# A change to a kernel

A Trainium2 kernel in Tile. Each change is traced through the code before it is run; then its result is given, and at the end why.

## The inputs

From the reference program:

~~~python
kernel_name = 'mk_conv_preact_d4_conv_nhwc128_8b66a7'
~~~

The reference program's inputs, by name, type and shape:

~~~text
x: float32 [4, 128, 128, 128]
L0_conv_w_off: float32 [72, 128]
L0_conv_b_off: float32 [72]
L0_conv_w_def: float32 [128, 128, 3, 3]
L1_conv_W: float32 [9, 128, 128]
L2_conv_Wself: float32 [128, 128]
L2_conv_Wm: float32 [128, 128]
L2_conv_Wk: float32 [128, 128]
L3_conv_norm_g: float32 [128]
L3_conv_norm_b: float32 [128]
L3_conv_left_w: float32 [128, 128]
L3_conv_left_b: float32 [128]
L3_conv_right_w: float32 [128, 128]
L3_conv_right_b: float32 [128]
L3_conv_lgate_w: float32 [128, 128]
L3_conv_lgate_b: float32 [128]
L3_conv_rgate_w: float32 [128, 128]
L3_conv_rgate_b: float32 [128]
L3_conv_ogate_w: float32 [128, 128]
L3_conv_ogate_b: float32 [128]
L3_conv_onorm_g: float32 [128]
L3_conv_onorm_b: float32 [128]
L3_conv_to_out_w: float32 [128, 128]
L3_conv_to_out_b: float32 [128]
~~~

## The kernel

This version passes the check below. Parts that the changes do not touch are left out, as marked.

~~~python
from contextlib import ExitStack
from functools import partial
from itertools import chain
import concourse.bass as bass
import concourse.tile as tile
from concourse import mybir
from concourse.masks import make_identity
from concourse._compat import with_exitstack
F32 = mybir.dt.float32
I32 = mybir.dt.int32
BF16 = mybir.dt.bfloat16
AF = mybir.ActivationFunctionType
ALU = mybir.AluOpType
AX = mybir.AxisListType
PSUM = bass.MemoryType.PSUM
DRAM = bass.MemoryType.DRAM
P = 128
B = 4
S = 128
NG = 4
NK = 9
NL = NK * NG
CG = P // NG
GS = 4
NGN = P // GS
PADW = S + 2
GN_EPS = 1e-5
LN_EPS = 1e-5
TAPS = 9
NQ = 4
DQ = P // NQ
RY, RX = 3, 4
# ... lines 33 to 44 stand in the diff
    c = Consts()
    c.ident = pool.tile([P, P], F32, name="ident")
    make_identity(nc, c.ident)
    c.ones = pool.tile([P, P], F32, name="ones")
    nc.vector.memset(c.ones, 1.0)
    c.mean = pool.tile([P, P], F32, name="mean")
    nc.vector.memset(c.mean, 1.0 / P)
# ... lines 52 to 56 left out
    nc.gpsimd.affine_select(
        out=gview, in_=gview, pattern=[[-GS, NGN], [0, GS]], compare_op=ALU.is_ge,
        fill=0.0, base=0, channel_multiplier=1,
    )
    nc.gpsimd.affine_select(
        out=gview, in_=gview, pattern=[[GS, NGN], [0, GS]], compare_op=ALU.is_ge,
        fill=0.0, base=GS - 1, channel_multiplier=-1,
# ... lines 64 to 67 left out
def scale_shift(nc, c, pool, mean, var, tag):
    std = pool.tile([P, 1], F32, name=f"std_{tag}")
    nc.scalar.activation(std, var, AF.Sqrt, bias=c.eps)
# ... lines 71 to 73 left out
    nc.vector.tensor_scalar(t, mean, s, -1.0, ALU.mult, ALU.mult)
    return std, s, t
def gn_free(nc, c, work, keep, psum, stats, tag):
# ... lines 77 to 85 left out
    nc.vector.tensor_tensor(d, mcol, mean_bc, ALU.subtract)
    nc.vector.tensor_tensor(d, d, d, ALU.mult)
    nc.vector.tensor_tensor(d, d, mv[:, :, 1], ALU.add)
    wide = work.tile([P, 2, NGN, GS], F32, name="gf_wide")
    nc.vector.tensor_copy(wide[:, 0], mcol.unsqueeze(2).to_broadcast([P, NGN, GS]))
    nc.vector.tensor_copy(wide[:, 1], d.unsqueeze(2).to_broadcast([P, NGN, GS]))
# ... lines 92 to 100 left out
def gn_part(nc, c, work, keep, psum, stats, tag):
# ... lines 102 to 108 left out
    nc.vector.tensor_tensor(d, mv[:, 0:1], mean, ALU.subtract)
    nc.vector.tensor_tensor(d, d, d, ALU.mult)
# ... lines 111 to 116 left out
def gn_steps(nc, c, work, keep, psum, stats, tag, got):
# ... lines 118 to 130 left out
    nc.vector.tensor_tensor(d, mcol, mean_bc, ALU.subtract)
    nc.vector.tensor_tensor(d, d, d, ALU.mult)
    nc.vector.tensor_tensor(d, d, mv[:, :, 1], ALU.add)
    wide = work.tile([P, 2, NGN, GS], F32, name="gf_wide")
    nc.vector.tensor_copy(wide[:, 0], mcol.unsqueeze(2).to_broadcast([P, NGN, GS]))
    nc.vector.tensor_copy(wide[:, 1], d.unsqueeze(2).to_broadcast([P, NGN, GS]))
# ... lines 137 to 142 left out
        )
    yield
    mvp = work.tile([P, 2], F32, name="gf_mvp")
    nc.vector.tensor_copy(mvp, col)
    yield
    got.extend(scale_shift(nc, c, keep, mvp[:, 0:1], mvp[:, 1:2], tag))
    yield
# ... lines 150 to 156 stand in the diff
        ps_g = ctx.enter_context(tc.tile_pool(name="l0ps_g", bufs=1, space=PSUM))
        ps_t = ctx.enter_context(tc.tile_pool(name="l0ps_t", bufs=2, space=PSUM))
        ps_v = ctx.enter_context(tc.tile_pool(name="l0ps_v", bufs=2, space=PSUM))
        ps_c = ctx.enter_context(tc.tile_pool(name="l0ps_c", bufs=1, space=PSUM))
        woff = wp.tile([P, 2 * NL], F32, name="woff")
# ... lines 162 to 176 stand in the diff
            nc.vector.memset(mask, 1.0)
            nc.gpsimd.affine_select(
                out=mask, in_=mask, pattern=[[1, LANES]], compare_op=ALU.is_ge,
                fill=0.0, base=0, channel_multiplier=-NS,
            )
            nc.gpsimd.affine_select(
# ... lines 183 to 240 stand in the diff
                nc.scalar.dma_start(
                    t[0:NXB, 0:2].rearrange("x r s c -> x (r s c)"), zrow
                )
# ... lines 244 to 263 stand in the diff
        three = ctx.enter_context(tc.tile_pool(name="l0three", bufs=3))
# ... lines 265 to 271 stand in the diff
            for r in range(S // RC):
                for h in range(2):
                    xc = one.tile([P, RC, S // 2], F32, name="xhalf")
                    nc.sync.dma_start(
                        xc, x[b, :, r * RC : (r + 1) * RC, h * S // 2 : (h + 1) * S // 2]
                    )
                    for _ in range(4):
# ... lines 279 to 285 left out
        def count_at_once(b, stats):
            for r in range(S // RC):
                xc = three.tile([P, RC, S], F32, name="xc", tag="v")
                nc.sync.dma_start(xc, x[b, :, r * RC : (r + 1) * RC, :])
                for g in range(NGN):
                    nc.vector.bn_stats(stats[:, g, r, :], xc[:, :, g * GS : (g + 1) * GS])
        def scales_of(b, stats):
            got = []
            yield from gn_steps(nc, c, one, keep, ps_g, stats, "x", got)
            _, s, t = got
            across = ps_g.tile([2 * NL, 2, P], F32, name="st_ps", tag="gn_ps")
            for i, v in enumerate((s, t)):
                diag = one.tile([P, P], F32, name=f"diag_{i}")
                nc.vector.tensor_scalar(diag, c.ident, v, None, ALU.mult)
                nc.tensor.matmul(
                    across[:, i], lhsT=c.ones[:, 0 : 2 * NL], rhs=diag, start=True, stop=True
                )
            yield
            st = keep.tile([2 * NL, 2, P], F32, name="st")
            nc.vector.tensor_copy(st, across)
            koff = keep.tile([2 * NL, S], F32, name="koff")
            nc.vector.tensor_scalar(koff, st[:, 1], wsum, boff, ALU.mult, ALU.add)
# ... lines 308 to 348 stand in the diff
                yield
                off = one.tile([2 * NL, RO, S], F32, name="off")
                nc.vector.tensor_tensor(
                    off, po, st[:, 0].unsqueeze(1).to_broadcast([2 * NL, RO, S]), ALU.mult
                )
                nc.gpsimd.tensor_tensor(
# ... lines 355 to 369 stand in the diff
                            ranges[:, i, n : n + 1], flat, AX.X, (ALU.max, ALU.min)[i]
                        )
# ... lines 372 to 408 stand in the diff
            for g in range(NG):
                nc.sync.dma_start(
                    t[g * NS : (g + 1) * NS, :, g * CG : (g + 1) * CG],
                    tabs[b][0:NXB, RY * SX * j : RY * SX * j + NS, g * CG : (g + 1) * CG].rearrange(
                        "x l c -> l x c"
# ... lines 414 to 446 stand in the diff
                    start=True, stop=True,
                )
            return vp
# ... lines 450 to 464 stand in the diff
        def finish(b, y0, y1, pc, xr, stats):
            y = y0
            while y < y1:
                r = y % RC
                if r == 0:
                    chunk[b] = two.tile([P, RC, S], F32, name="x1c")
                n = min(RC - r, y1 - y)
                nc.vector.scalar_tensor_tensor(
                    chunk[b][:, r : r + n, :], pc[:, y - y0 : y - y0 + n, :], 0.0,
# ... lines 474 to 476 left out
                if y % RC == 0:
                    to_count.extend(
                        (stats[:, g, y // RC - 1, :], chunk[b][:, :, g * GS : (g + 1) * GS])
                        for g in range(NGN)
                    )
                    nc.sync.dma_start(x1[b, :, y - RC : y, :], chunk[b])
        def count(n):
            for _ in range(min(n, len(to_count))):
                nc.vector.bn_stats(*to_count.pop(0))
        def convolved(b, y0, y1, terms, stats, first, each):
            n = y1 - y0
            xr = one.tile([P, RY, S], F32, name="xres")
            nc.sync.dma_start(xr[:, 0:n], x[b, :, y0:y1, :])
            pc = ps_c.tile([P, RY, S], F32, name="conv_ps")
            todo = [(term, kx) for term in terms for kx in range(3)]
            for m, ((ky, at, v, k0, r0, r1), kx) in enumerate(todo):
# ... lines 493 to 499 stand in the diff
            yield
            finish(b, y0, y1, pc, xr, stats)
        def terms_of(j, before, now):
            if j == 0:
                return 0, 1, [(2, 0, now, 6, 2, 3), (1, 0, now, 3, 1, 2), (0, 0, now, 0, 0, 1)]
            return RY * j - 2, RY * j + 1, [
                (0, 0, before, 0, 1, 3), (1, 0, before, 3, 2, 3),
                (0, 2, now, 0, 0, 1), (2, 0, now, 6, 0, 3), (1, 1, now, 3, 0, 2),
            ]
        blocks = [(b, j) for b in range(B) for j in range(NYB)]
        norms = [None] * B
        ready = [0] * B
        beside = {"now": None, "norms": [], "rows": 0, "count": iter(())}
# ... lines 513 to 516 left out
        def counting(b):
            stats = one.tile([P, NGN, S // RC, 6], F32, name="stats0")
            yield from count_of(b, stats)
            beside["norms"].append(scales_of(b, stats))
        def step():
            if beside["now"] is None:
                b, y0 = divmod(beside["rows"], S)
                if beside["norms"]:
# ... lines 525 to 531 stand in the diff
                next(beside["now"])
            except StopIteration:
                beside["now"] = None
# ... lines 535 to 542 stand in the diff
        rows_in, spreads, tentss, ms = {}, {}, {}, {}
        made = [0, 0, 0]
# ... lines 545 to 561 stand in the diff
        def load_row(n):
# ... lines 563 to 569 stand in the diff
        for n in range(3):
            load_group(n)
        count_at_once(0, stats)
        for _ in scales_of(0, stats):
            pass
        load_row(0)
# ... lines 576 to 584 stand in the diff
            if n + 1 < len(blocks):
                pixel_tiles[n + 1] = load_pixels(*blocks[n + 1])
            pix = pixel_tiles.pop(n)
            m = ms.pop(n).rearrange("p k r c -> p (k r) c")
# ... lines 589 to 614 stand in the diff
                    next(beside["count"], None)
                elif b + 1 < B:
                    beside["count"] = counting(b + 1)
            for _ in convs:
                pass
            if j == 0:
                if b:
                    count(len(to_count))
                    beside["norms"].append(x1_norm(b - 1, stats))
                stats = one.tile([P, NGN, S // RC, 6], F32, name="stats1")
            if not end:
                convs = convolved(b, *terms_of(j, before, v), stats, 6 if j else 9, 2)
            else:
                keep_samples(*vps)
                vps = None
                ve = one.tile([P, 3, 1, PADW], F32, name="ve")
                vek = ve.rearrange("p k r c -> p (k r) c")
                for i in range(NG_X):
                    keep_samples(sample(me, pix, i, 3), vek, i, 3)
# ... lines 634 to 641 left out
        for _ in convs:
            pass
        count(len(to_count))
        beside["norms"].append(x1_norm(B - 1, stats))
        while step():
            pass
        ends = wp.tile([2 * NL, 2], F32, name="ends")
        nc.vector.tensor_reduce(ends[:, 0:1], ranges[:, 0], AX.X, ALU.max)
        nc.vector.tensor_reduce(ends[:, 1:2], ranges[:, 1], AX.X, ALU.min)
        most = wp.tile([2 * NL, 1], F32, name="most")
        nc.vector.scalar_tensor_tensor(most, ends[:, 1:2], -1.0, ends[:, 0:1], ALU.mult, ALU.max)
# ... lines 653 to 656 left out
        row = wp.tile([1, 1], F32, name="most_row")
        nc.vector.tensor_reduce(row, most_ps, AX.X, ALU.max)
        nc.vector.tensor_scalar(row, row, 1.0, None, ALU.is_gt)
        far = small.tile([1, 1], I32, name="far")
        nc.vector.tensor_copy(far, row)
        return norms, far
def deform_general(tc, c, norms, x, w_off, b_off, w_def, x1, imgs):
    nc = tc.nc
    RC = 16
    RB = 4
    YB = 8
    with ExitStack() as ctx:
        wp = ctx.enter_context(tc.tile_pool(name="l0w", bufs=1))
        keep = ctx.enter_context(tc.tile_pool(name="l0keep", bufs=2))
        one = ctx.enter_context(tc.tile_pool(name="l0one", bufs=1))
        two = ctx.enter_context(tc.tile_pool(name="l0two", bufs=2))
        three = ctx.enter_context(tc.tile_pool(name="l0three", bufs=3))
        ps_g = ctx.enter_context(tc.tile_pool(name="l0ps_g", bufs=1, space=PSUM))
        ps_i = ctx.enter_context(tc.tile_pool(name="l0ps_i", bufs=1, space=PSUM))
        ps_o = ctx.enter_context(tc.tile_pool(name="l0ps_o", bufs=1, space=PSUM))
        ps_t = ctx.enter_context(tc.tile_pool(name="l0ps_t", bufs=3, space=PSUM))
        ps_c = ctx.enter_context(tc.tile_pool(name="l0ps_c", bufs=2, space=PSUM))
        woff = wp.tile([P, 2 * NL], F32, name="woff")
        nc.scalar.dma_start(woff, w_off)
        wdef = wp.tile([P, NK, P], F32, name="wdef")
        nc.scalar.dma_start(wdef, w_def)
        base = wp.tile([P, 2, 3, 3, NG], F32, name="base")
        basei = wp.tile([P, 2, 3, 3, NG], I32, name="basei")
        nc.gpsimd.iota(
            basei[:, 0], pattern=[[1, 3], [0, 3], [0, NG]], base=0, channel_multiplier=0
        )
        nc.gpsimd.iota(
            basei[:, 1], pattern=[[0, 3], [1, 3], [0, NG]], base=0, channel_multiplier=1
        )
        nc.vector.tensor_copy(base, basei)
        base = base.rearrange("p d i j g -> p (d i j g)")
        boff = wp.tile([P, 2 * NL], F32, name="boff")
        nc.scalar.dma_start(boff, b_off.partition_broadcast(P))
        nc.vector.tensor_tensor(base, base, boff, ALU.add)
        rowi = wp.tile([P, S], I32, name="rowi")
        nc.gpsimd.iota(rowi, pattern=[[1, S]], base=0, channel_multiplier=0)
        row = wp.tile([P, S], F32, name="row")
        nc.vector.tensor_copy(row, rowi)
        groupi = wp.tile([P, NK, NG], I32, name="groupi")
        nc.gpsimd.iota(
            groupi, pattern=[[0, NK], [PADW, NG]], base=0, channel_multiplier=0
        )
        group = wp.tile([P, NK, NG], F32, name="group")
# ... lines 705 to 708 left out
        wsum = wp.tile([P, 2 * NL], F32, name="wsum")
        nc.vector.tensor_copy(wsum, wsum_ps)
        rim = wp.tile([104, 5, 3 * 2 * CG], F32, name="rim")
        nc.vector.memset(rim, 0.0)
        for img in imgs:
            edge = img.rearrange("(p r x) e -> p r (x e)", p=104, r=5)
            nc.scalar.dma_start(edge[:, :, 0 : 2 * CG], rim[:, :, 0 : 2 * CG])
            nc.scalar.dma_start(edge[:, :, (PADW * 2 - 3) * 2 * CG :], rim)
        def norm_and_table(b):
            stats = one.tile([P, NGN, S // RC, 6], F32, name="stats0")
            for r in range(S // RC):
                xc = two.tile([P, RC, S], F32, name="xstat")
                nc.sync.dma_start(xc, x[b, :, r * RC : (r + 1) * RC, :])
# ... lines 722 to 724 left out
            _, s, t = gn_free(nc, c, one, keep, ps_g, stats, "x")
            koff = keep.tile([P, 2 * NL], F32, name="koff")
            nc.vector.scalar_tensor_tensor(koff, wsum, t, base, ALU.mult, ALU.add)
            got[b] = (s, koff)
            yield
            table = imgs[b].rearrange("(y x) (k e) -> x y k e", x=PADW, k=2)
            def block():
                return three.tile([P, YB, NG, 2, CG], F32, name="pair")
            def put(tile_, y, n):
                src = tile_[:, 0:n].rearrange("p y g k e -> p (y g) (k e)")
                rows = slice(y * NG, (y + n) * NG)
                nc.sync.dma_start(table[1 : S + 1, rows, 0, :], src)
                nc.scalar.dma_start(table[0:S, rows, 1, :], src)
            now = block()
            nc.vector.memset(now[:, 0, :, 0, :], 0.0)
            for y0 in range(0, S, YB):
                xr = two.tile([P, YB, S], F32, name="xrows")
                nc.sync.dma_start(xr, x[b, :, y0 : y0 + YB, :])
                after = block()
                if y0 + YB == S:
                    nc.vector.memset(after[:, 0, :, 1, :], 0.0)
                    nc.vector.memset(after[:, 1], 0.0)
                for h in range(0, YB, 4):
                    pt = ps_i.tile([P, 4, NG, CG], F32, name="img_ps")
                    for i in range(4):
                        nc.tensor.transpose(
                            pt[:, i].rearrange("p g e -> p (g e)"), xr[:, h + i, :], c.ident
                        )
                    nc.scalar.activation(
                        now[:, h : h + 4, :, 1, :], pt, AF.Identity, bias=t, scale=s
                    )
                    n = min(4, YB - h - 1)
                    nc.scalar.activation(
                        now[:, h + 1 : h + 1 + n, :, 0, :], pt[:, 0:n], AF.Identity, bias=t, scale=s
                    )
                    if n < 4:
                        nc.scalar.activation(
                            after[:, 0, :, 0, :], pt[:, 3], AF.Identity, bias=t, scale=s
                        )
                put(now, y0, YB)
                now = after
# ... lines 766 to 768 left out
        def samples(b, y0, s, koff, xr):
# ... lines 770 to 774 left out
            nc.vector.scalar_tensor_tensor(
                pf, po, s, koff.unsqueeze(1).to_broadcast([P, RB, 2 * NL]), ALU.mult, ALU.add
            )
            nc.vector.tensor_tensor(
                p[:, :, 0, :], p[:, :, 0, :],
                row[:, y0 : y0 + RB].unsqueeze(2).to_broadcast([P, RB, NL]), ALU.add,
            )
            nc.vector.tensor_scalar(pf, pf, 0.0, float(S + 1), ALU.max, ALU.min)
            fi = two.tile([P, RB, 2, NL], I32, name="floori")
# ... lines 784 to 787 left out
            nc.vector.tensor_tensor(over, f, p, ALU.is_gt)
            nc.vector.tensor_tensor(f, f, over, ALU.subtract)
            fr = two.tile([P, 2, RB, 2, NL], F32, name="frac")
            nc.vector.tensor_tensor(fr[:, 1], p, f, ALU.subtract)
            nc.vector.tensor_scalar(fr[:, 0], fr[:, 1], -1.0, 1.0, ALU.mult, ALU.add)
            at = two.tile([P, RB, NL], F32, name="at")
            nc.vector.scalar_tensor_tensor(
                at, f[:, :, 0, :], float(NG * PADW), f[:, :, 1, :], ALU.mult, ALU.add
            )
            idx = two.tile([P, RB, NL], I32, name="idx")
            nc.vector.tensor_tensor(
                idx, at, group.unsqueeze(1).to_broadcast([P, RB, NL]), ALU.add
# ... lines 800 to 808 left out
        for _ in norm_and_table(0):
            pass
        for b in range(B):
# ... lines 812 to 814 left out
            for y0 in range(0, S, RB):
# ... lines 816 to 820 left out
                pc = ps_c.tile([P, RB, S], F32, name="conv_ps")
                for i in range(RB):
# ... lines 823 to 842 left out
                    for k in range(0, NK, 3):
                        pt = ps_t.tile([P, 3, S], F32, name="val_ps")
# ... lines 845 to 852 left out
                r0 = y0 % RC
# ... lines 854 to 869 left out
def scan_layer(tc, c, small, x1, w, norms, x2T):
    nc = tc.nc
    RB = 4
    PAD = TAPS // 2
    WP = S + 2 * PAD
    HB = B // 2
# ... lines 876 to 879 left out
    with ExitStack() as ctx:
        wp = ctx.enter_context(tc.tile_pool(name="l1w", bufs=1))
        two = ctx.enter_context(tc.tile_pool(name="l1two", bufs=2))
        three = ctx.enter_context(tc.tile_pool(name="l1three", bufs=3))
        ps_x = ctx.enter_context(tc.tile_pool(name="l1ps_x", bufs=4, space=PSUM))
        ps_c = ctx.enter_context(tc.tile_pool(name="l1ps_c", bufs=4, space=PSUM))
        wt = wp.tile([P, TAPS, P], F32, name="wconv")
        nc.scalar.dma_start(wt, w.rearrange("k i o -> i k o"))
        carry = [
            [wp.tile([P, HB, WP], F32, name=f"carry_{i}_{h}") for h in range(2)] for i in range(2)
# ... lines 890 to 893 left out
        def rows(y0):
# ... lines 895 to 910 left out
        ready = {0: turned(chunks[0], 0)}
        for y in range(S):
# ... lines 913 to 920 left out
            if y:
                for h in range(2):
                    pc = ps_c.tile([P, HB, S], F32, name="conv1_ps")
                    for k in range(TAPS):
                        nc.tensor.matmul(
                            pc, lhsT=wt[:, k, :], rhs=old[h][:, :, k : k + S],
# ... lines 927 to 941 left out
            if i == RB - 1:
# ... lines 943 to 949 left out
                part = two.tile([P, B, S], F32, name="part")
# ... lines 951 to 954 left out
def message_and_triangle(tc, c, x2T, counted, w2, w3, out):
# ... lines 956 to 961 left out
    with ExitStack() as ctx:
        wp = ctx.enter_context(tc.tile_pool(name="l3w", bufs=1))
# ... lines 964 to 987 left out
        with tc.tile_pool(name="l3prep", bufs=1) as prep, tc.tile_pool(
            name="l3ps_w", bufs=2, space=PSUM
        ) as ps_w:
# ... lines 991 to 1006 left out
            nc.vector.tensor_scalar(bwide, c.ones, bcol, None, ALU.mult)
            gained = prep.tile([P, NP_], F32, name="gained")
            nc.vector.tensor_scalar(gained, raw, gcol, None, ALU.mult)
# ... lines 1010 to 1024 left out
        one = ctx.enter_context(tc.tile_pool(name="l3one", bufs=1))
        two = ctx.enter_context(tc.tile_pool(name="l3two", bufs=2))
        ps_s = ctx.enter_context(tc.tile_pool(name="l3ps_s", bufs=2, space=PSUM))
        ps_a = ctx.enter_context(tc.tile_pool(name="l3ps_a", bufs=4, space=PSUM))
        ps_b = ctx.enter_context(tc.tile_pool(name="l3ps_b", bufs=2, space=PSUM))
        for b in range(B):
# ... lines 1031 to 1033 left out
            _, _, s2, t2 = gn_part(nc, c, two, two, ps_s, stats2[:, b], "x2")
            ws = one.tile([P, P], F32, name="ws")
            nc.vector.tensor_scalar(ws, wself, s2, None, ALU.mult)
            tsum = two.tile([P, 1], F32, name="tsum")
            nc.vector.tensor_scalar(tsum, t2, float(S), None, ALU.mult)
            msg = one.tile([P, 2, S], F32, name="msg")
            nc.vector.tensor_scalar(msg[:, 0], sum_w[:, b], s2, tsum, ALU.mult, ALU.add)
            nc.vector.tensor_scalar(msg[:, 1], sum_h[:, b], s2, tsum, ALU.mult, ALU.add)
            twide = one.tile([P, S], F32, name="twide")
            nc.vector.tensor_scalar(twide, c.ones, t2, None, ALU.mult)
# ... lines 1044 to 1063 left out
            for y0 in range(0, S, 16):
                nc.scalar.activation(
                    X[:, y0 : y0 + 16, :], X[:, y0 : y0 + 16, :], AF.Identity, bias=t3, scale=s3
                )
            back = one.tile([P, P], F32, name="back")
            nc.vector.tensor_scalar(back, c.ident, std3, None, ALU.mult)
            mwide = one.tile([P, P], F32, name="mwide")
            nc.vector.tensor_scalar(mwide, c.ones, m3, None, ALU.mult)
# ... lines 1072 to 1089 left out
            nc.scalar.activation(rstd, pv, AF.Sqrt, bias=c.eps)
            nc.vector.reciprocal(rstd, rstd)
            prod = []
            for q in range(NQ):
# ... lines 1094 to 1096 left out
                for j0 in range(0, S, 4):
# ... lines 1098 to 1103 left out
                    for j in range(4):
                        nc.vector.scalar_tensor_tensor(
                            pre[:, j], pp[:, j], rstd[:, j0 + j : j0 + j + 1], pbias[:, cols],
                            ALU.mult, ALU.add,
# ... lines 1108 to 1110 left out
                    nc.vector.tensor_tensor(
                        left[:, j0 : j0 + 4, :], pre[:, :, 0:DQ], sig[:, :, 0:DQ], ALU.mult
                    )
                    nc.gpsimd.tensor_tensor(
                        right[:, j0 : j0 + 4, :], pre[:, :, DQ : 2 * DQ], sig[:, :, DQ:], ALU.mult
                    )
                for d0 in range(0, DQ, 4):
                    pt = ps_b.tile([P, 4, S], F32, name="tri_ps", tag="ps_b")
                    for d in range(4):
                        nc.tensor.matmul(
                            pt[:, d], lhsT=right[:, :, d0 + d], rhs=left[:, :, d0 + d],
                            start=True, stop=True,
                        )
                    nc.scalar.copy(left[:, :, d0 : d0 + 4], pt.rearrange("p d j -> p j d"))
                prod.append(left)
            gcols = slice(NQ * 4 * DQ, NP_)
            for j0 in range(0, S, JB):
# ... lines 1128 to 1134 left out
                nc.vector.tensor_scalar(mu, mu, 1.0 / P, None, ALU.mult)
                cen = two.tile([P, JB, P], F32, name="cen")
                for q in range(NQ):
                    nc.vector.tensor_tensor(
                        cen[:, :, q * DQ : (q + 1) * DQ], prod[q][:, j0 : j0 + JB, :],
                        mu.unsqueeze(2).to_broadcast([P, JB, DQ]), ALU.subtract,
# ... lines 1141 to 1145 left out
                nc.scalar.activation(rs, rs, AF.Sqrt, bias=c.eps, scale=1.0 / P)
                nc.vector.reciprocal(rs, rs)
                gate = one.tile([P, JB, P], F32, name="gate")
                for h in range(0, JB, 4):
# ... lines 1150 to 1155 left out
                    for j in range(4):
                        jj = j0 + h + j
                        nc.vector.scalar_tensor_tensor(
                            gate[:, h + j], pg[:, j], rstd[:, jj : jj + 1], pbias[:, gcols],
                            ALU.mult, ALU.add,
                        )
                nc.scalar.activation(gate, gate, AF.Sigmoid)
                for j in range(JB):
                    nc.vector.scalar_tensor_tensor(
                        cen[:, j], cen[:, j], rs[:, j : j + 1], og, ALU.mult, ALU.mult
                    )
                nc.gpsimd.tensor_tensor(
                    cen, cen, ob.unsqueeze(1).to_broadcast([P, JB, P]), ALU.add
                )
                nc.vector.tensor_tensor(cen, cen, gate, ALU.mult)
                res = two.tile([P, JB, P], F32, name="res")
                for h in range(0, JB, 4):
                    pt = ps_b.tile([P, 4, P], F32, name="gT_ps", tag="ps_b")
                    for j in range(4):
                        nc.tensor.transpose(pt[:, j], cen[:, h + j], c.ident)
                    gT = two.tile([P, 4, P], F32, name="gT")
                    nc.scalar.copy(gT, pt)
# ... lines 1178 to 1183 left out
                    nc.vector.tensor_tensor(
                        res[:, h : h + 4], po, lastb.unsqueeze(1).to_broadcast([P, 4, P]), ALU.add
# ... lines 1186 to 1188 left out
def tile_preact_convs(ctx: ExitStack, tc: tile.TileContext, x, w_off, b_off, w_def, w_conv,
                      wself_T, wm_T, wk_T, *rest):
    nc = tc.nc
    *w3, out = rest
    cpool = ctx.enter_context(tc.tile_pool(name="consts", bufs=1))
    small = ctx.enter_context(tc.tile_pool(name="small", bufs=1))
    dram = ctx.enter_context(tc.tile_pool(name="dram", bufs=1, space=DRAM))
    c = make_consts(nc, cpool)
# ... lines 1197 to 1205 stand in the diff
    norms, far = deform_layer(tc, c, small, x, w_off, b_off, w_def, x1, tabs, offs)
    with tc.If(nc.values_load(far, min_val=0, max_val=1) > 0):
        deform_general(tc, c, norms, x, w_off, b_off, w_def, x1, imgs)
    counted = scan_layer(tc, c, small, x1, w_conv, norms, x2T)
    message_and_triangle(tc, c, x2T, counted, (wself_T, wm_T, wk_T), w3, out)
_L3 = ["norm_g", "norm_b", "left_w", "left_b", "right_w", "right_b", "lgate_w", "lgate_b",
       "rgate_w", "rgate_b", "ogate_w", "ogate_b", "onorm_g", "onorm_b", "to_out_w", "to_out_b"]
def kernel(**inputs):
# ... lines 1214 to 1219 left out
    laid = {
        "x": a["x"],
        "w_off": a["L0_conv_w_off"].reshape(NG, NK, 2, P).transpose(3, 2, 1, 0).reshape(P, 2 * NL),
        "b_off": a["L0_conv_b_off"].reshape(NG, NK, 2).transpose(2, 1, 0).reshape(1, 2 * NL),
        "w_def": a["L0_conv_w_def"].reshape(P, P, NK).transpose(1, 2, 0),
# ... lines 1225 to 1239 left out
    args.append(
        nc.dram_tensor("out_0_dram", (B, S, S, P), F32, kind="ExternalOutput").ap()
# ... lines 1242 to 1246 left out
~~~

## The check

Each version is built for the chip and then run in the instruction-level simulator with its race detector on. The run must end, and the outputs must be finite and agree with the reference within bounds. A version can fail by a data race, a semaphore race, a deadlock, NaN or inf, wrong values, a read of memory that it has not written, or a refusal by the build. The simulator fills memory that was never written with NaN and refuses most reads of bytes that still belong to an earlier tile. Tile gives a tile its slot at its first write; tiles of one tag take their slots in the order in which the code first writes them, while other ready work may be reordered; a deadlock over slots is found when the kernel is built.

## Change 1, to the kernel above

~~~diff
--- before.py
+++ after.py
@@ -33,12 +33,14 @@
 SY, SX = RY + 2, RX + 2
 NS = SY * SX
 LANES = NS * NG
-NXB = S // RX
-NG_X = NXB // 4
+NXB = S // RX + 1
+NG_X = S // RX // 4
 NYB = S // RY + 1
 NSPLIT = 3
-NPAR = (NK + 1) // 2
-OW = PADW + 2
+NPART = 2 * NSPLIT
+OW = S + 4
+OH = S + 6
+NROW = OH * OW
 class Consts:
     pass
 def make_consts(nc, pool):
@@ -150,7 +152,9 @@
 def deform_layer(tc, c, small, x, w_off, b_off, w_def, x1, tabs, offs):
     nc = tc.nc
     RC = 16
+    RP = 8
     RO = 4
+    NROWS = 1 + NG * NPART
     NB = RY * PADW
     with ExitStack() as ctx:
         wp = ctx.enter_context(tc.tile_pool(name="l0w", bufs=1))
@@ -162,15 +166,14 @@
         nc.scalar.dma_start(woff, w_off)
         boff = wp.tile([2 * NL, 1], F32, name="boff")
         nc.scalar.dma_start(boff, b_off.rearrange("o n -> n o"))
-        wneg = wp.tile([P, NK, P], F32, name="wneg")
-        nc.scalar.dma_start(wneg, w_def)
-        nc.vector.tensor_scalar(wneg, wneg, -1.0, None, ALU.mult)
+        wdef = wp.tile([P, NK, P], F32, name="wdef")
+        nc.scalar.dma_start(wdef, w_def)
         wsum_ps = ps_g.tile([2 * NL, 1], F32, name="wsum_ps", tag="gn_ps")
         nc.tensor.matmul(wsum_ps, lhsT=woff, rhs=c.ones[:, 0:1], start=True, stop=True)
         wsum = wp.tile([2 * NL, 1], F32, name="wsum")
         nc.vector.tensor_copy(wsum, wsum_ps)
         ranges = wp.tile([2 * NL, 2, B * S // RO], F32, name="ranges")
-        spread = wp.tile([P, LANES], BF16, name="spread")
+        spread = wp.tile([P, RX, P], BF16, name="spread")
         nc.vector.memset(spread, 0.0)
         with tc.tile_pool(name="l0prep", bufs=1) as prep:
             mask = prep.tile([NG, LANES], F32, name="mask")
@@ -183,58 +186,47 @@
                 out=mask, in_=mask, pattern=[[-1, LANES]], compare_op=ALU.is_ge,
                 fill=0.0, base=NS - 1, channel_multiplier=NS,
             )
-            mask16 = prep.tile([NG, LANES], BF16, name="mask16")
-            nc.vector.tensor_copy(mask16, mask)
-            ones16 = prep.tile([1, LANES], BF16, name="ones16")
-            nc.vector.memset(ones16, 1.0)
-            placei = prep.tile([1, 2, LANES], I32, name="placei")
-            nc.gpsimd.iota(
-                placei[:, 0], pattern=[[0, NG * SY], [-1, SX]], base=0, channel_multiplier=0
-            )
-            nc.gpsimd.iota(
-                placei[:, 1], pattern=[[0, NG], [-1, SY], [0, SX]], base=0, channel_multiplier=0
-            )
-            place16 = prep.tile([1, 2, LANES], BF16, name="place16")
-            nc.vector.tensor_copy(place16, placei)
+            mask = mask.rearrange("p (g y x) -> p g y x", y=SY, x=SX)
+            picks = prep.tile([NG, 2, 3, RX, LANES], BF16, name="picks")
+            nc.vector.memset(picks, 0.0)
+            for d in range(2):
+                for place in range(RX):
+                    for after, factors in ((-1, (-1, 1, 0)), (0, (1, -2, 1)), (1, (0, 1, 0))):
+                        at = place + 1 + after
+                        if at >= (SX, SY)[d]:
+                            continue
+                        for i, f in enumerate(factors):
+                            to = picks[:, d, i, place].rearrange(
+                                "p (g y x) -> p g y x", y=SY, x=SX
+                            )
+                            to, of = (
+                                (v[:, :, :, at] if d == 0 else v[:, :, at]) for v in (to, mask)
+                            )
+                            if i == 2 and f:
+                                nc.vector.memset(to, 1.0)
+                            elif f:
+                                nc.vector.tensor_scalar(to, of, float(f), None, ALU.mult)
             for q in range(4):
                 p0 = 32 * q
-                nc.sync.dma_start(spread[p0 : p0 + 1, :], ones16)
-                nc.sync.dma_start(spread[p0 + 1 : p0 + 2, :], place16[:, q // 2, :])
-                for n in range(NSPLIT):
-                    p1 = p0 + 2 + n * NG
-                    nc.sync.dma_start(spread[p1 : p1 + NG, :], mask16)
-            bx = prep.tile([P, OW], I32, name="bx")
-            nc.gpsimd.iota(
-                bx[:, 0:S], pattern=[[0, NXB], [1, RX]], base=1, channel_multiplier=0
-            )
-            nc.gpsimd.iota(bx[:, S:OW], pattern=[[1, OW - S]], base=RX + 1, channel_multiplier=0)
-            by = prep.tile([P, RY + 1], I32, name="by")
-            nc.gpsimd.iota(by, pattern=[[1, RY + 1]], base=1, channel_multiplier=0)
-            def moving(name, taps, rows, first):
+                nc.scalar.dma_start(
+                    spread[p0 : p0 + 1, :, 0:LANES], picks[0:1, q // 2, 2]
+                )
+                for n in range(NPART):
+                    p1 = p0 + 1 + n
+                    nc.scalar.dma_start(
+                        spread[p1 : p0 + NROWS : NPART, :, 0:LANES], picks[:, q // 2, n // NSPLIT]
+                    )
+            def moving(name, taps, rows):
                 t = wp.tile([P, taps, rows, OW], BF16, name=name)
                 nc.vector.memset(t, 0.0)
                 for q in range(4):
-                    p0 = 32 * q
-                    nc.vector.memset(t[p0 : p0 + 2], 1.0)
-                    if q < 2:
-                        nc.vector.tensor_copy(
-                            t[p0 : p0 + 1].rearrange("p k r c -> p (k r) c"),
-                            bx[p0 : p0 + 1].unsqueeze(1).to_broadcast([1, taps * rows, OW]),
-                        )
-                    else:
-                        for k in range(taps):
-                            nc.vector.tensor_copy(
-                                t[p0 : p0 + 1, k],
-                                by[p0 : p0 + 1, first : first + rows].unsqueeze(2).to_broadcast(
-                                    [1, rows, OW]
-                                ),
-                            )
+                    nc.vector.memset(t[32 * q : 32 * q + 1], 1.0)
                 return t
-            places = [moving(f"places_{i}", NPAR, RY, 0) for i in range(3)]
-            last = moving("places_last", 2, 1, RY)
+            parts_of = [moving(f"parts_of_{i}", 6, RY) for i in range(3)]
+            last = moving("parts_of_last", 2, 1)
             zrow = prep.tile([NXB, 2 * SX * P], F32, name="zrow")
             nc.vector.memset(zrow, 0.0)
-            zoff = prep.tile([NSPLIT * NG, 2 * OW], BF16, name="zoff")
+            zoff = prep.tile([NL * NSPLIT, 2, 4 * OW], BF16, name="zoff")
             nc.vector.memset(zoff, 0.0)
             for b in range(B):
                 t = tabs[b].rearrange("x (r s) c -> x r s c", s=SX)
@@ -244,20 +236,19 @@
                 nc.scalar.dma_start(
                     t[0:NXB, S + 2 : S + 3].rearrange("x r s c -> x (r s c)"), zrow[:, 0 : SX * P]
                 )
-                for r0 in range(0, S, NXB):
-                    nc.scalar.dma_start(
-                        t[0:1, 2 + r0 : 2 + r0 + NXB, 0:2].rearrange("x r s c -> (x r) (s c)"),
-                        zrow[:, 0 : 2 * P],
-                    )
-                for k in range(NK):
-                    ky = k // 3
-                    for d in range(2):
-                        o = offs[b][d, k % 2, :, k // 2]
-                        if ky < 2:
-                            n = 2 - ky
-                            nc.scalar.dma_start(o[:, (PADW - n) * OW :], zoff[:, 0 : n * OW])
-                        if ky > 0:
-                            nc.scalar.dma_start(o[:, 0 : ky * OW], zoff[:, 0 : ky * OW])
+                for r0 in range(0, S, NXB - 1):
+                    for xb, s0, n in ((0, 0, 2), (NXB - 1, 2, RX)):
+                        nc.scalar.dma_start(
+                            t[xb : xb + 1, 2 + r0 : 1 + r0 + NXB, s0 : s0 + n].rearrange(
+                                "x r s c -> (x r) (s c)"
+                            ),
+                            zrow[0 : NXB - 1, 0 : n * P],
+                        )
+                o = offs[b].rearrange("(p h) c -> p h c", p=NL * NSPLIT)
+                for h in range(2):
+                    o2 = o[:, 2 * h : 2 * h + 2]
+                    nc.scalar.dma_start(o2[:, :, 0 : 2 * OW], zoff[:, :, 0 : 2 * OW])
+                    nc.scalar.dma_start(o2[:, :, (S + 2) * OW :], zoff)
         keep = ctx.enter_context(tc.tile_pool(name="l0keep", bufs=2))
         one = ctx.enter_context(tc.tile_pool(name="l0one", bufs=1))
         two = ctx.enter_context(tc.tile_pool(name="l0two", bufs=2))
@@ -265,7 +256,7 @@
         pixels = [wp.tile([P, NXB, P], F32, name=f"pixels_{i}") for i in range(2)]
         for t in pixels:
             nc.vector.memset(t, 0.0)
-        parts = wp.tile([2 * NL, NSPLIT, RC * OW + 4], BF16, name="parts")
+        parts = wp.tile([2 * NL, NPART, RP, OW], BF16, name="parts")
         nc.vector.memset(parts, 0.0)
         scales = {}
         def count_of(b, stats):
@@ -308,41 +299,35 @@
             scales[b] = (s, t, st, koff)
             yield
         loaded = {}
-        to_store = []
         def load_group(n):
             if n not in loaded and n < B * S // RO:
                 b, y = n * RO // S, n * RO % S
                 loaded[n] = three.tile([P, RO, S], F32, name="xin")
                 nc.sync.dma_start(loaded[n], x[b, :, y : y + RO, :])
-        def store(n):
-            for _ in range(min(n, len(to_store))):
-                to_store.pop(0)()
         def prepared(b, y0):
             s, t, st, koff = scales[b]
             table = tabs[b].rearrange("x (r s) c -> x r s c", s=SX)
-            for h in range(0, RC, RO):
+            for h in range(0, RP, RO):
                 n = (b * S + y0 + h) // RO
                 load_group(n)
                 load_group(n + 1)
                 load_group(n + 2)
                 xc = loaded.pop(n)
-                if h % (2 * RO) == 0:
+                if h == 0:
                     rows = one.tile([P, 2 * RO, P], F32, name="rows")
                 pt = ps_g.tile([P, RO, P], F32, name="img_ps", tag="gn_ps")
                 for i in range(RO):
                     nc.tensor.transpose(pt[:, i], xc[:, i, :], c.ident)
                 yield
-                h0 = h % (2 * RO)
-                nc.scalar.activation(rows[:, h0 : h0 + RO], pt, AF.Identity, bias=t, scale=s)
-                if h0:
-                    r0 = 2 + y0 + h - RO
+                nc.scalar.activation(rows[:, h : h + RO], pt, AF.Identity, bias=t, scale=s)
+                if h + RO == RP:
                     for q in range(RX):
                         src = rows[q:S:RX]
-                        nc.sync.dma_start(table[0:NXB, r0 : r0 + 2 * RO, q + 2, :], src)
-                        if q >= 2:
-                            nc.sync.dma_start(
-                                table[1 : NXB + 1, r0 : r0 + 2 * RO, q - 2, :], src
-                            )
+                        for x0, at in ((0, q + 2), (1, q - 2)):
+                            if at >= 0:
+                                nc.sync.dma_start(
+                                    table[x0 : x0 + NXB - 1, 2 + y0 : 2 + y0 + RP, at, :], src
+                                )
                 yield
                 po = ps_g.tile([2 * NL, RO, S], F32, name="off_ps", tag="gn_ps")
                 nc.tensor.matmul(po, lhsT=woff, rhs=xc, start=True, stop=True)
@@ -355,15 +340,11 @@
                     off, off, koff.unsqueeze(1).to_broadcast([2 * NL, RO, S]), ALU.add
                 )
                 yield
-                if h == 0:
-                    store(len(to_store))
                 flat = off.rearrange("p r c -> p (r c)")
                 rest = one.tile([2 * NL, RO, S], F32, name="rest")
                 left = off
                 for i in range(NSPLIT):
-                    part = parts[:, i, h * OW : (h + RO) * OW].rearrange(
-                        "p (r c) -> p r c", c=OW
-                    )[:, :, 2 : S + 2]
+                    part = parts[:, i, h : h + RO, 2 : S + 2]
                     nc.scalar.copy(part, left)
                     if i < 2:
                         nc.vector.tensor_reduce(
@@ -372,37 +353,40 @@
                     if i + 1 < NSPLIT:
                         nc.gpsimd.tensor_tensor(rest, left, part, ALU.subtract)
                         left = rest
+                    nc.vector.scalar_tensor_tensor(
+                        parts[:, NSPLIT + i, h : h + RO, 2 : S + 2], off, 0.0, part,
+                        ALU.is_gt, ALU.mult,
+                    )
                     yield
-            def store_tap(k, d):
-                ky, kx = k // 3 - 1, k % 3 - 1
-                r0 = (y0 + ky + 1) * OW
-                p0 = d * NL + k * NG
-                nc.sync.dma_start(
-                    offs[b][d, k % 2, :, k // 2, r0 : r0 + RC * OW].rearrange(
-                        "(n g) c -> g n c", g=NG
-                    ),
-                    parts[p0 : p0 + NG, :, 1 - kx : 1 - kx + RC * OW],
-                )
-                if (k, d) == (NK - 1, 1):
-                    ready[b] = y0 + RC
-            to_store.extend(partial(store_tap, k, d) for k in range(NK) for d in range(2))
-        def load_places(b, j):
-            t = places[(b * NYB + j) % 3]
-            for q in range(4):
-                n = NPAR - q % 2
-                nc.sync.dma_start(
-                    t[32 * q + 2 : 32 * q + 2 + NSPLIT * NG, 0:n].rearrange("p k r c -> p k (r c)"),
-                    offs[b][1 - q // 2, q % 2, :, 0:n, j * RY * OW : (j + 1) * RY * OW],
-                )
-            if j + 1 == NYB:
-                for q in range(4):
-                    n = 2 - q % 2
+            at = (y0 + 2) * OW
+            nc.sync.dma_start(
+                offs[b].rearrange("(l n) c -> l n c", n=NPART)[:, :, at : at + RP * OW],
+                parts.rearrange("l n r c -> l n (r c)"),
+            )
+            ready[b] = y0 + RP
+        def load_parts(t, b, j, rows, taps):
+            for d in range(2):
+                for kx in range(3):
+                    p0 = 64 * (1 - d) + 32 * (kx // 2) + 1
+                    k0 = kx % 2 * len(taps)
+                    first = ((d * 3 + taps[0]) * 3 + kx) * NG * NPART
                     nc.sync.dma_start(
-                        last[32 * q + 2 : 32 * q + 2 + NSPLIT * NG, 0:n].rearrange(
+                        t[p0 : p0 + NROWS - 1, k0 : k0 + len(taps)].rearrange(
                             "p k r c -> p k (r c)"
                         ),
-                        offs[b][1 - q // 2, q % 2, :, 3 : 3 + n, (PADW - 1) * OW :],
-                    )
+                        bass.AP(
+                            offs[b].tensor,
+                            offs[b].offset
+                            + first * NROW + (RY * j + 2 - taps[0]) * OW + 2 - kx,
+                            [[NROW, NROWS - 1], [3 * NG * NPART * NROW - OW, len(taps)],
+                             [1, rows * OW]],
+                        ),
+                    )
+        def load_offsets(b, j):
+            t = parts_of[(b * NYB + j) % 3]
+            load_parts(t, b, j, RY, (0, 1, 2))
+            if j + 1 == NYB:
+                load_parts(last, b, NYB, 1, (2,))
             return t
         def load_pixels(b, j):
             t = pixels[(b * NYB + j) % 2]
@@ -414,33 +398,36 @@
                     ),
                 )
             return t
-        def spread_offsets(par, src, k, rows):
+        def spread_offsets(src, kx, slot, rows, first):
             tp = ps_t.tile([P, 2, 512], F32, name="t_ps")
             n = rows * PADW
-            for d in range(2):
-                p0 = 64 * d + 32 * par
+            for i in range(RX):
+                p0 = 32 * (kx // 2)
                 nc.tensor.matmul(
-                    tp[0:LANES, d, 0:n].rearrange("p (r c) -> p r c", c=PADW),
-                    lhsT=spread[p0 : p0 + 14, :],
-                    rhs=src[p0 : p0 + 14, k, :, 0:PADW], start=True, stop=True,
-                )
+                    tp[:, 0, 0:n].rearrange("p (r c) -> p r c", c=PADW)[:, :, i:PADW:RX],
+                    lhsT=spread[p0 : p0 + NROWS, i, :],
+                    rhs=src[p0 : p0 + NROWS, slot, :, i:PADW:RX], start=True, stop=True,
+                )
+                if i < rows:
+                    p0 += 64
+                    nc.tensor.matmul(
+                        tp[:, 1, i * PADW : (i + 1) * PADW],
+                        lhsT=spread[p0 : p0 + NROWS, first + i, :],
+                        rhs=src[p0 : p0 + NROWS, slot, i, 0:PADW], start=True, stop=True,
+                    )
             return tp, n
         def tents(tp, n):
-            d = three.tile([LANES, 2, NB], F32, name="dist")
-            nc.scalar.activation(d[:, :, 0:n], tp[0:LANES, :, 0:n], AF.Abs)
-            nc.scalar.activation(d[:, 0, 0:n], d[:, 0, 0:n], AF.Relu, bias=1.0, scale=-1.0)
-            return d, n
-        def product(m, d, n, engine):
-            nc.vector.tensor_scalar(
-                d[:, 1, 0:n], d[:, 1, 0:n], 1.0, 1.0, ALU.min, ALU.subtract
-            )
-            engine.tensor_tensor(m, d[:, 1, 0:n], d[:, 0, 0:n], ALU.mult)
+            tent = three.tile([LANES, NB], F32, name="tent")
+            nc.scalar.copy(tent[:, 0:n], tp[0:LANES, 0, 0:n])
+            return tp, tent, n
+        def product(m, tp, tent, n):
+            nc.vector.tensor_tensor(m, tp[0:LANES, 1, 0:n], tent[:, 0:n], ALU.mult)
         def sample(m, pix, i, rows):
             n = rows * RX
             vp = ps_v.tile([P, 4 * n + 2 * rows], F32, name="v_ps")
-            for h in range(4):
+            for h in range(4 if i + 1 < NG_X else 5):
                 xb = 4 * i + h
-                w = RX + 2 if xb + 1 == NXB else RX
+                w = RX if h < 4 else 2
                 nc.tensor.matmul(
                     vp[:, h * n : h * n + rows * w].rearrange("p (k c) -> p k c", c=w),
                     lhsT=pix[0:LANES, xb, :], rhs=m[:, :, RX * xb : RX * xb + w],
@@ -450,15 +437,15 @@
         def keep_samples(vp, v, i, rows):
             n = rows * RX
             c0 = 4 * RX * i
-            full = 4 if i + 1 < NG_X else 3
-            nc.vector.tensor_copy(
-                v[:, :, c0 : c0 + full * RX].rearrange("p k (h c) -> p k h c", c=RX),
-                vp[:, 0 : full * n].rearrange("p (h k c) -> p k h c", h=full, c=RX),
-            )
-            if full < 4:
+            to = v[:, :, c0 : c0 + 4 * RX].rearrange("p k (h c) -> p k h c", c=RX)
+            of = vp[:, 0 : 4 * n].rearrange("p (h k c) -> p k h c", h=4, c=RX)
+            if i % 2:
+                nc.scalar.copy(to, of)
+            else:
+                nc.vector.tensor_copy(to, of)
+            if i + 1 == NG_X:
                 nc.vector.tensor_copy(
-                    v[:, :, c0 + full * RX :],
-                    vp[:, full * n :].rearrange("p (k c) -> p k c", c=RX + 2),
+                    v[:, :, c0 + 4 * RX :], vp[:, 4 * n :].rearrange("p (k c) -> p k c", c=2)
                 )
         chunk = {}
         to_count = []
@@ -493,7 +480,7 @@
                 if m >= first and (m - first) % each == 0:
                     yield
                 nc.tensor.matmul(
-                    pc[:, at : at + r1 - r0, :], lhsT=wneg[:, 3 * ky + kx, :],
+                    pc[:, at : at + r1 - r0, :], lhsT=wdef[:, 3 * ky + kx, :],
                     rhs=v[:, k0 + kx, r0:r1, kx : kx + S],
                     start=m == 0, stop=m + 1 == len(todo),
                 )
@@ -525,7 +512,7 @@
                     beside["now"] = beside["norms"].pop(0)
                 elif b < B and b in scales:
                     beside["now"] = prepared(b, y0)
-                    beside["rows"] += RC
+                    beside["rows"] += RP
                 else:
                     return False
             try:
@@ -535,8 +522,7 @@
             return True
         def need(b, row):
             while ready[b] <= min(row, S - 1):
-                store(len(to_store))
-                if ready[b] <= min(row, S - 1) and not step():
+                if not step():
                     next(beside["count"], None)
         DONE = [1, 2, 3, 5, 6, 7, 8, 9]
         assert len(DONE) == NG_X
@@ -545,17 +531,15 @@
         def advance(stage, upto):
             while made[stage] < min(upto, NK * len(blocks)):
                 n, k = divmod(made[stage], NK)
+                ky, kx = divmod(k, 3)
                 if stage == 0:
-                    spreads[n, k] = spread_offsets(k % 2, rows_in[n], k // 2, RY)
+                    spreads[n, k] = spread_offsets(rows_in[n], kx, kx % 2 * 3 + ky, RY, 0)
                 elif stage == 1:
                     tentss[n, k] = tents(*spreads.pop((n, k)))
                 else:
                     if k == 0:
                         ms[n] = two.tile([LANES, NK, RY, PADW], F32, name="m")
-                    product(
-                        ms[n][:, k].rearrange("p r c -> p (r c)"), *tentss.pop((n, k)),
-                        nc.gpsimd if k % 2 else nc.vector,
-                    )
+                    product(ms[n][:, k].rearrange("p r c -> p (r c)"), *tentss.pop((n, k)))
                 made[stage] += 1
         def target(unit):
             return NK * (unit // NG_X + 1) + DONE[unit % NG_X]
@@ -563,7 +547,7 @@
             if n < len(blocks):
                 b, j = blocks[n]
                 need(b, RY * j + 2)
-                rows_in[n] = load_places(b, j)
+                rows_in[n] = load_offsets(b, j)
         order = {getattr(mybir.EngineType, e) for e in ("PE", "Activation", "DVE", "Pool", "SP")}
         ctx.enter_context(tc.manual_schedule(engines=order))
         stats = one.tile([P, NGN, S // RC, 6], F32, name="stats0")
@@ -576,9 +560,9 @@
         load_row(1)
         pixel_tiles = {0: load_pixels(*blocks[0])}
         for k in range(NK + 2):
+            advance(2, k - 1)
             advance(0, k + 1)
             advance(1, k)
-            advance(2, k - 1)
         vps, before, convs, stats = None, None, iter(()), None
         for n, (b, j) in enumerate(blocks):
             load_row(n + 2)
@@ -589,26 +573,20 @@
             end = j + 1 == NYB
             if end:
                 me = one.tile([LANES, 3, PADW], F32, name="me")
-                ends = [None] * 3
             v = three.tile([P, NK, RY, PADW], F32, name="v")
             vk = v.rearrange("p k r c -> p (k r) c")
             for i in range(NG_X):
                 unit = n * NG_X + i
                 if vps is not None:
                     keep_samples(*vps)
-                advance(0, target(unit + 2))
                 next(convs, None)
+                advance(2, target(unit))
+                if end and i < 3:
+                    product(me[:, i, :], *tents(*spread_offsets(last, i, i % 2, 1, RY)))
                 vps = sample(m, pix, i, NK * RY), vk, i, NK * RY
                 advance(1, target(unit + 1))
-                advance(2, target(unit))
-                if end and i < 6:
-                    kx = i // 2
-                    if i % 2 == 0:
-                        ends[kx] = spread_offsets(kx % 2, last, kx // 2, 1)
-                    else:
-                        product(me[:, kx, :], *tents(*ends[kx]), nc.vector)
+                advance(0, target(unit + 2))
                 count(6)
-                store(3)
                 for _ in range(2 if ready[b] < min(S, RY * j + 26) else 1):
                     step()
                 if not (j == 0 and i == 0):
@@ -1197,9 +1175,9 @@
     imgs = [
         dram.tile([PADW * NG * PADW, 4 * CG], F32, name=f"img_{b}") for b in range(B)
     ]
-    tabs = [dram.tile([NXB + 1, (S + 3) * SX, P], F32, name=f"tab_{b}") for b in range(B)]
+    tabs = [dram.tile([NXB, (S + 3) * SX, P], F32, name=f"tab_{b}") for b in range(B)]
     offs = [
-        dram.tile([2, 2, NSPLIT * NG, NPAR, PADW * OW], BF16, name=f"off_{b}") for b in range(B)
+        dram.tile([2 * NL * NPART, NROW], BF16, name=f"off_{b}") for b in range(B)
     ]
     x1 = dram.tile([B, S, S, S], F32, name="x1")
     x2T = dram.tile([B, P, S, S], F32, name="x2T")
~~~

### Trace

1. The diff, hunk by hunk.
 - Constants: NXB 32 to 33, NG_X stays 8, NPART 6, OW 132, OH 134, NROW = OH*OW; NPAR is gone.
 - `deform_layer` head: RP = 8 and NROWS = 25. `wneg` becomes `wdef`, and `spread` becomes [P, RX, P].
 - Prep: `picks` replaces mask16/ones16/place16. The `parts_of` tiles replace `places`. `zoff` is [108, 2, 528], with new zero writes to `tabs` and `offs`.
 - `parts` becomes [72, 6, 8, 132].
 - `prepared` works on 8 rows, adds products of `off` > 0, and stores with one DMA in place of `to_store`.
 - `load_parts`/`load_offsets` use a hand-built AP on `offs`.
 - `spread_offsets` makes several matmuls per `t_ps`. `tents` copies half 0 only, and `product` now reads `tp` half 1.
 - `sample`/`keep_samples`: a fifth matmul for the last 2 columns, and copies split over two engines.
 - Conv weight sign; `beside["rows"] += RP`; `need` loses `store`.
 - `advance` and unit loop: stage order is 2, 1, 0, and the edge row `last` runs for i < 3.
 - DRAM shapes of `tabs` and `offs`.

2. Shapes. RY, RX = 3, 4, so NB = 390, NYB = 43, SY = 5, SX = 6, LANES = 120. NG_X = 128//4//4 = 8 agrees with `len(DONE)` = 8. `vp` has 4*108 + 54 = 486 fp32, one bank. PSUM banks: ps_g 1, ps_t 2 x 2 = 4, ps_v 2, ps_c 1, which is 8. The space closes only with `ps_t` at bufs=2, a line the diff leaves alone.

3. SBUF. `parts` was 3*(16*132+4)*2 = 12696 B and is 6*8*132*2 = 12672 B. `parts_of` is 6*3*132*2 = 4752 B against 3960 B, three times. `pixels` grows 512 B each. The old `dist` took 3*3120 B and `tent` takes 3*1560 B. Growth is small or negative.

4. `picks` and `spread`. Does any slice run out? For d = 1, place = 3, after = 1, `at` = 5 meets SY = 5 and `continue` takes it; for d = 0 the largest `at` is 5 < 6. `spread[p1 : p0 + NROWS : NPART]` with n = 0 gives rows 1, 7, 13, 19, and n = 5 gives 6, 12, 18, 24: four rows, matching the NG = 4 partitions of `picks`. Row p0 takes `picks[0:1, q // 2, 2]`. The step is in dim 0 of a DMA. `spread` is zeroed first, so columns 120 to 127 are written too. Closed.

5. `offs`. 2*NL*NPART = 432 rows = 108*4, so `"(p h) c -> p h c"` holds. The tail `(S + 2) * OW :` has 4*132 elements, as `zoff` has. Interior stores cover rows y0+2 to y0+9, up to row 129; zeros cover 0, 1 and 130 to 133. Columns 0, 1, 130, 131 come from `parts`, which is zeroed. For taps (0,1,2), row start RY*j + 2 - ky + 1 unit of column shift 2 - kx: ky = 0, j = 42 starts at row 128 and spans 3 rows, to 130, plus a shift into 131. In bounds. The middle step 3*4*6*NROW - OW lowers the start one row per ky, matching `2 - taps[0]`. Partition rows: 24 from p0 + 1, inside NROWS. Closed.

6. `tabs`. The zero loop for `(NXB - 1, 2, RX)` fills slots 2 to 5 of block 32. Data goes to blocks 0 to 31 at q+2 and blocks 1 to 32 at q-2. Block 0 slots 0, 1 are zeroed. Every slot has a writer.

7. `spread_offsets` writes. Half 0 columns i:130:4 for i = 0..3 cover 0 to 129. Half 1 rows i < 3 cover 390 columns. For `last`, rows = 1 and first = 3, so `first + i` = 3 only, legal in RX = 4. Each `start=True` clears the bits of its bank, but nothing accumulates there, so data stays, as the Trainium skill's PSUM page says that only bits are cleared. Closed.

8. Lifetime of `t_ps`. Before, `tents` read both halves into `dist` and the PSUM tile was finished at stage 1. Now `tents` returns `tp` and `product` reads `tp[0:LANES, 1, 0:n]`, so a slot is held from stage 0 to stage 2. Question: do more than two tiles have to be alive at once?

9. Prologue by hand: `advance(2, k - 1)`, then `advance(0, k + 1)`. The difference is 2 and the products come first. At k = 10 made = [11, 10, 9]. Fits two slots.

10. Steady units, counting from the next block's first tap, with DONE = 1,2,3,5,6,7,8,9. At i = 0 products reach 1, tents 2, spreads 3. At i = 1 products reach 2, tents 3, spreads 5. Spreads 3 and 4 are issued with 2 alive: spread 4 needs the slot of tile 2, whose product comes at i = 2. Is that already a cycle? Product 2 needs tent 2, which `advance(1, ...)` issued before, and `keep_samples` at i = 2 needs a `sample` issued before spread 4. A wait on a later DVE instruction need not be a cycle. What lies between on DVE includes `count(6)` and the `step()` calls; two steps may put the `po` matmul on PE behind spread 4 and its `off` read on DVE ahead of product 2. That would be a cycle, possible but dependent on the phase of `prepared`. Left open.

11. The end block, j = 42, say n = 42, b = 0, with a next block present so the cap `NK * len(blocks)` does not bind. At i = 2: `advance(2, target(unit))` brings products to 3, so products 0, 1, 2 are issued. Spreads stand at 5 from i = 1, so tiles 3 and 4 have been first written and not yet multiplied. They hold both `ps_t` slots.

12. Next line: `if end and i < 3: product(me[:, i, :], *tents(*spread_offsets(last, i, i % 2, 1, RY)))`. Its `t_ps` is a third tile of the tag. It needs the release of tile 3 or 4, that is product 3 or product 4. Both are issued at i = 3, by `advance(2, ...)` to 5.

13. Can product 3 run first? On DVE it stands after the `me` product, and `tc.manual_schedule(engines=order)` names DVE, PE and Activation. The `me` product needs its `tents`, which needs the blocked spread. Moreover tents stand at 3: tent 3 is issued by `advance(1, target(unit + 1))`, after the edge row's tent. Even with free reordering, the tag `tent` is first written in code order, so tent 3 follows the edge tent. The chain is: edge spread, slot, product 3, tent 3, edge tent, edge spread. It closes on itself.

14. For i = 0 in the same block: spreads 2, products 1, one tile alive plus the edge row's, which fits. For i = 1: spreads 3, products 2, again one alive. Only i = 2 breaks, because DONE jumps from 3 to 5.

15. The old code at that place: `ends[kx] = spread_offsets(...)` needed only stage 1 of earlier tiles, and `advance(1, target(unit + 1))` ran before it. The reordering alone closes the cycle; the longer hold only adds product 3 to the chain.

16. Remaining places. `keep_samples` for i = 7 reads 54 values at `4 * n`, written by h = 4 with w = 2. `need` loops on `step()` and `next`, and `ready[b]` now moves at the end of `prepared`. Neither produces an earlier refusal in the printed lines.

17. Weighing: the cycle of steps 11 to 13 is certain on every schedule and is found over slots at build; the one in step 10 is possible and of the same kind. Data values never get to matter. The forecast is a deadlock over the two `t_ps` slots.

Verdict before the run: it deadlocks (chance of passing: 5 in 100).

### Result

The version deadlocked.

~~~text
DeadlockException: Deadlock detected!
Tile t_ps_954 (needed by I-955, InstMatmult from kernel.py::406) is waiting for a slot of tag 't_ps' (without tag= or offset=, a tile's tag is its name) of pool 'l0ps_t' (bufs=2); all of that tag's slots are held by t_ps_920, t_ps_946.
Tile xin_1018 (needed by I-1019, InstDMACopy from kernel.py::306) is waiting for a slot of tag 'xin' (without tag= or offset=, a tile's tag is its name) of pool 'l0three' (bufs=3); all of that tag's slots are held by xin_844, xin_869, xin_928.
If the tiles on a line above must be live at the same time, raise bufs= for their tag or give some of them another tag.
  line 1221, in kernel: with _tile.TileContext(nc) as tc:
~~~

## Trying a fix

Step 10 holds: t_ps_920 is its tile 2, t_ps_946 spread 3, t_ps_954 spread 4, whose first matmul is I-955. The line for xin_1018 follows from PE standing still. Steps 11 to 13 give the edge row's cycle, so both places need the older product issued first.

~~~diff
--- before.py
+++ after.py
@@ -531,4 +531,7 @@
         def advance(stage, upto):
             while made[stage] < min(upto, NK * len(blocks)):
+                if stage == 0:
+                    advance(1, made[0] - 1)
+                    advance(2, made[0] - 1)
                 n, k = divmod(made[stage], NK)
                 ky, kx = divmod(k, 3)
@@ -583,4 +586,6 @@
                 advance(2, target(unit))
                 if end and i < 3:
+                    advance(1, made[0] - 1)
+                    advance(2, made[0] - 1)
                     product(me[:, i, :], *tents(*spread_offsets(last, i, i % 2, 1, RY)))
                 vps = sample(m, pix, i, NK * RY), vk, i, NK * RY
~~~

Before each spread at most one earlier tile still lacks its product, the edge row's included, so every slot release precedes its waiter in program order. Products come at most one tap earlier, and the first tap of the next block does not move, so two m tiles suffice. PSUM and SBUF totals stay. The remaining risk is a fault that the build refusal hid, in the new offset layout, the interleaved PSUM writes or the values; that seems moderate. Chance of passing: 82 in 100.

The patched version passed the check.

The run confirms that both circles are gone for the build and the simulator; the patched version was not run on a chip. It cures the fault and keeps the two-stage hold of `t_ps`. In every block that has a next block, product 2 now stands before spread 4 at i = 1 and product 3 before spread 5 at i = 2; in end blocks with a next block product 3 also stands before the edge row's spread. Within stage 0 the call `advance(1, made[0] - 1)` adds nothing, since the tents are already issued. Neither hunk was run alone.

## Why change 1 failed

The rule comes from the message and the code's order: under a manual order, the last read that frees a slot must not wait, through its data or through its engine's order, for the write that needs the slot. Here spread 4 waits on PE for the slot of tile 2, the `po` matmul stands behind it on PE, the `off` read on DVE waits for that matmul, and product 2, which frees the slot, stands behind the `off` read. Issuing the read first, as the patch does, is enough to avoid this, though not every later read closes a circle. In the kernel before the change, `tents` read both halves into `dist`, so ACT freed each `t_ps` slot at stage 1, with no product on DVE in between.

On a chip. The build stops while the instructions are being ordered, so no program exists and nothing reaches a chip.

The trace in hindsight. The forecast was right, but the deciding steps 11 to 13 named a later place. The slot count there is sound for block 42, i = 2; no run of the failing version reached it. The reported stop is the circle of step 10, in block 0 at i = 1.

Step 10 left it "dependent on the phase of `prepared`". The ids fix the phase: the `xin` load 8 after the held tile, and the transposes with it, are the first step of i = 0. `ready[0]` is 16 there, below 26, so each unit takes two steps, and the `rows` activation is the second step of i = 0. So the `po` matmul and its DVE read fall in i = 1, ahead of the product.

Step 17 is too weak where it says "the one in step 10 is possible". With that phase the circle is certain too, and it is met first.

Step 14 is too narrow: "Only i = 2 breaks" holds for the edge row's own tile. Later in the i = 1 unit, spreads go to 5 with products at 2, three live tiles, which is the overrun that stopped the build in block 0. At i = 2 of every block that has a next block spreads go to 6 with products at 3, again three live tiles, which step 10 did not count.

The patched version has neither circle: before each spread, the edge row's included, at most one earlier tile still lacks its product.

To carry over. When a change moves the last read of a PSUM tile to a later pipeline stage under a manual order, count the live tiles at every jump of the schedule table from the first block on. Where they exceed bufs, list what stands on the releasing engine before the release and whether it waits for the blocked engine.
